# A change to a kernel

A Trainium2 kernel in raw Bass. Each change is traced through the code before it is run; then its result is given, and at the end why.

## The inputs

The reference program's inputs, by name, type and shape:

~~~text
L0_attn_x: float32 [1, 4096, 512]
L0_attn_w_qkv: float32 [1536, 512]
L0_attn_w_out: float32 [512, 512]
L0_attn_w_c1: float32 [128, 512]
L0_attn_w_c2: float32 [1, 128]
L0_ffn_w_gate: int8 [512, 2048]
L0_ffn_w_up: int8 [512, 2048]
L0_ffn_w_down: int8 [2048, 512]
L0_ffn_s_gate: float32 [2048]
L0_ffn_s_up: float32 [2048]
L0_ffn_s_down: float32 [512]
~~~

## The kernel

This version passes the check below. Parts that the changes do not touch are left out, as marked.

~~~python
from contextlib import ExitStack
import concourse.bass as bass
from concourse import mybir
F32 = mybir.dt.float32
F16 = mybir.dt.float16
BF16 = mybir.dt.bfloat16
I32 = mybir.dt.int32
ALU = mybir.AluOpType
ACT = mybir.ActivationFunctionType
AX = mybir.AxisListType
P = 128
EMB = 512
HEADS = 16
HEAD_DIM = EMB // HEADS
HALF = HEAD_DIM // 2
# ... lines 16 to 20 left out
KC = EMB // P
TILE = 512
NB = TILE // P
# ... lines 24 to 31 left out
def done(kind, instruction, steps=1):
    instruction.then_inc(kind[0], steps)
def wait(kind, eng, tile, n):
    sem, per_tile = kind
    value = tile * per_tile + (n + 1)
    if isinstance(value, int) and value <= 0:
        return
    eng.wait_ge(sem, value)
def free_view(ap, dims, offset=0):
    return bass.AP(ap.tensor, ap.offset + offset, [list(ap.ap[0])] + [list(d) for d in dims])
def build(nc, x, xT, w_qkvT, w_outT, w_gate, w_up, w_down, s_gate, s_up, s_down, rope, mask_mid, mask_first, unit,
# ... lines 43 to 48 left out
    with ctx:
# ... lines 50 to 53 left out
        wqkv = sb("wqkv", [P, KC, 3 * EMB], F32)
# ... lines 55 to 82 left out
        v_own = sb("v_own", [P, NB, HEADS, 2, HEAD_DIM], F16)
# ... lines 84 to 87 left out
        v_scale = sb("v_scale", [P, 2], F32)
# ... lines 89 to 131 left out
        bank = [ctx.enter_context(nc.psum_tensor(f"bank{i}", [P, 512], F32)) for i in range(8)]
        bank32 = [b[:, :] for b in bank]
        S_BANKS, O_BANK = (4, 6, 5), 7
# ... lines 135 to 140 left out
        DOWN_BANKS = (5, 7)
        FIRST_PARTS = (2, 2, 1, 1)
        LAST_HALVES = (slice(0, EMB // 2), slice(EMB // 2, EMB))
        LAST_BANKS = (6, 7)
        def ev(name, per_tile):
            return sem(name), per_tile
        v_done = ev("v_done", NB)
# ... lines 148 to 160 left out
        proj_done = ev("proj_done", NB)
        v_high = ev("v_high", NB)
# ... lines 163 to 170 left out
        x_summed = ev("x_summed", 8)
        o_product = ev("o_product", 12)
        o_first_kept = ev("o_first_kept", 2)
        o_summed = ev("o_summed", 16)
        front_o_added = ev("front_o_added", 4)
# ... lines 176 to 181 stand in the diff
        rope_read = ev("rope_read", NB)
        rope_done = ev("rope_done", NB)
# ... lines 184 to 193 left out
        v_low = ev("v_low", NB)
        o_kept = ev("o_kept", STEPS // 2)
        down_read = ev("down_read", NB)
        ln2_chain = ev("ln2_chain", 4 * NB)
        y_ready = ev("y_ready", NB)
        proj_read = ev("proj_read", NB)
# ... lines 200 to 240 left out
        def wait_qkT(eng, a, j):
            if isinstance(a, int) and a == 0:
                for half in range(FIRST_PARTS[j]):
                    eng.wait_ge(first_qkT_in[j][half], 32)
# ... lines 245 to 251 left out
        def wait_x1T(eng, f, half):
            wait(x1T_in[half], eng, f, 31)
        def wait_xT(eng, a, j):
            if isinstance(a, int) and a == 0 and j < 2:
                for k in range(KC):
                    eng.wait_ge(first_xT_in[k], 16)
            else:
                wait(xT_in[j], eng, a - 1 if j < 2 else a, 15)
# ... lines 260 to 270 left out
        def x_sums(i):
            flat = (ffn_tmp[:, :, :].rearrange("p a n -> p (a n)"), probs[:, :, :, :].rearrange("p a h c -> p (a h c)"))[i]
            return flat.rearrange("p (s k t) -> p s k t", s=4, k=KC // 2)
        def x_quarters(i):
            low, high = slice(0, KC // 2), slice(KC // 2, KC)
            front, back = xT_sb[:, 2 * i, :, :], xT_sb[:, 2 * i + 1, :, :]
            return front[:, low, :], front[:, high, :], back[:, low, :], back[:, high, :]
        def w_quarters():
            low, high = slice(0, KC // 2), slice(KC // 2, KC)
            even, odd = slice(0, EMB), slice(EMB, 2 * EMB)
            return wqkv[:, low, even], wqkv[:, low, odd], wqkv[:, high, even], wqkv[:, high, odd]
        HALF_EMB = EMB // 2
        SWAPPED = 4 * P
        def o_quarters(i):
            front, back = (o_rows[:, 2 * i + b, :].rearrange("p (k t) -> p k t", k=KC) for b in range(2))
            low, high = slice(0, KC // 2), slice(KC // 2, KC)
# ... lines 287 to 292 left out
        def out_quarters():
            low, high = slice(0, KC // 2), slice(KC // 2, KC)
            left, right = slice(0, HALF_EMB), slice(HALF_EMB, EMB)
            return wout[:, low, left], wout[:, low, right], wout[:, high, left], wout[:, high, right]
        def added_out(n):
            home = (wg, wu)[n // 2]
            return home[:, n % 2 * (KC // 2):(n % 2 + 1) * (KC // 2), 0:SWAPPED].bitcast(F32)
        def o_places(i):
            return tuple(bank32[b][:, 0:HALF_EMB] for b in ((0, 1, 4, 6), (2, 3, 4, 6))[i])
        def o_kept_products(i):
            flat = (ffn_tmp[:, :, :].rearrange("p a n -> p (a n)"), probs[:, :, :, :].rearrange("p a h c -> p (a h c)"))
            first, third, fourth, second = [flat[part == 3 if i == 0 else part != 3][:, at * HALF_EMB:(at + 1) * HALF_EMB]
                                            for part, at in enumerate(((0, 1, 2, 0), (1, 2, 3, 3))[i])]
            return first, second, third, fourth
        def o_kept_rows(i):
            first, second, third, fourth = o_kept_products(i)
            return (free_view(first, [[2 * HALF_EMB, 2], [1, HALF_EMB]]), free_view(third, [[HALF_EMB, 2], [1, HALF_EMB]]))
# ... lines 310 to 314 left out
        SUM_BACK = (5, 5)
        SUM_BACK_LEFT = (6, 6)
# ... lines 317 to 322 stand in the diff
        def proj_bank(j):
            return bank32[FIRST_PROJ_BANKS[j]]
        def s_bank(s, ffn):
            return bank32[S_BANKS[s % 3] if ffn or s >= 3 else FIRST_S_BANKS[s]]
# ... lines 327 to 343 left out
        def low_operands(j, i, ffn):
# ... lines 345 to 348 left out
            high = free_view(qk_split[j % 2][:, z, 0, 0, part], [[P, HEADS], [0, 2], [1, HALF]])
# ... lines 350 to 372 left out
        def _(sp):
            def load_xT(a, j, ffn=True):
                wait(*((pv_done, sp, a - 1, STEPS - 1) if ffn else (v_done, sp, a - 1, j)))
# ... lines 376 to 381 left out
            def turn_qk(a, j, sides=range(2)):
                if j == 2 and not (isinstance(a, int) and a == 0):
                    for half in range(2):
                        wait_x1T(sp, a - 1, half)
# ... lines 386 to 394 left out
            def first_turn_qk(j):
                wait_qk_low(sp, 0, j)
                sp.sem_inc(passed, 1)
                heads = HEADS // FIRST_PARTS[j]
                for part in range(FIRST_PARTS[j]):
                    for z in range(2):
                        at = (z * HEADS + part * heads) * P
                        sp.dma_start_transpose(turned_block(z, j)[:, part * heads:(part + 1) * heads, :],
                                               split_flat[j % 2][:, at:at + heads * P]).then_inc(first_qkT_in[j][part], 16)
# ... lines 404 to 411 left out
            def cross_v(a, j):
                wait(v_low, sp, a, j)
                for src, dst, b in ((slice(0, WINDOW), slice(WINDOW, P), j), (slice(WINDOW, P), slice(0, WINDOW), j + 1)):
                    sp.dma_start(v_cross[dst, b, :, :, :].rearrange("p h z d -> p (h z d)"),
                                 v_own[src, j, :, :, :].rearrange("p h z d -> p (h z d)")).then_inc(v_cross_in[j][0], 16)
# ... lines 417 to 420 left out
            def turn_probs(a, s, ffn):
                wait(pv_done, sp, a, s - (4 if ffn else FIRST_TURNED))
                sp.sem_inc(passed, 1)
                if ffn and s in (2, 3):
                    wait(ln2_chain, sp, a - 2, 4 * s)
# ... lines 426 to 437 left out
            for k in range(KC):
                sp.dma_start(wqkv[:, k, 0:EMB], w_src[:, k, 0:EMB]).then_inc(wq_even_in[k], 16)
            for k in range(KC):
                sp.dma_start(wqkv[:, k, EMB:2 * EMB], w_src[:, k, EMB:2 * EMB]).then_inc(wq_odd_in[k], 16)
# ... lines 442 to 444 left out
            sp.dma_start(wqkv[:, :, 2 * EMB:], w_src[:, :, 2 * EMB:]).then_inc(wv_in, 16)
            sp.dma_start(next_xT.rearrange("p (k s) -> p k s", k=KC),
                         xT.rearrange("(k p) s -> p k s", p=P)[:, :, TILE:2 * TILE]).then_inc(next_xT_in, 16)
            sp.dma_start(sdown[:, :], s_down.to_broadcast([P, EMB])).then_inc(sdown_in, 16)
            sp.dma_start(wout[:, :, :], w_outT.rearrange("(k p) n -> p k n", p=P)).then_inc(wout_in, 16)
            sp.dma_start(x1[:, :, :], x[0:TILE, :].rearrange("(b p) n -> p b n", p=P)).then_inc(first_rows_in, 16)
            def first():
# ... lines 452 to 472 left out
            def body(t, attn, ffn, more, first_x1=False):
                a, f = t, t - 1
                if attn:
# ... lines 476 to 495 left out
                    wait(proj_done, sp, a, NB - 1)
# ... lines 497 to 508 left out
        def _(pool):
# ... lines 510 to 516 left out
            def split_probs(a, s, ffn):
                wait(probs_high, pool, a, s)
                place = split_place(s, ffn)
# ... lines 520 to 534 left out
            def sum_second_x():
                sums = x_sums(1)
                front_low, front_high, back_low, back_high = x_quarters(1)
# ... lines 538 to 540 left out
                pool.tensor_tensor(sums[:, 0, :, :], back_low, back_high, ALU.add).then_inc(x_summed[0], 1)
                pool.tensor_tensor(sums[:, 2, :, :], front_low, back_low, ALU.subtract).then_inc(x_summed[0], 1)
                pool.wait_ge(x_summed[0], 1)
                pool.tensor_tensor(sums[:, 1, :, :], sums[:, 0, :, :], front_low, ALU.subtract).then_inc(x_summed[0], 1)
                pool.wait_ge(x_summed[0], 3)
                pool.tensor_tensor(sums[:, 3, :, :], front_high, sums[:, 1, :, :], ALU.subtract).then_inc(x_summed[0], 1)
# ... lines 547 to 560 left out
            def add_out_weights(a, f, n):
                low_left, low_right, high_left, high_right = out_quarters()
                if n == 0:
                    wait(up_done, pool, f, 3)
                    last = pool.tensor_tensor(added_out(2), high_right, low_right, ALU.subtract)
                elif n == 1:
                    wait(out_weights_added, pool, a - 1, 0)
                    last = pool.tensor_tensor(added_out(1), added_out(2), low_left, ALU.add)
                elif n == 2:
                    wait(out_weights_added, pool, a - 1, 1)
                    last = pool.tensor_tensor(added_out(3), high_left, added_out(1), ALU.subtract)
# ... lines 572 to 577 stand in the diff
                    wait(up_done, pool, f, 7)
                    wait(o_kept, pool, a, 3)
                    last = pool.tensor_tensor(added_o(0, 0), back_low, back_high, ALU.add)
                elif n == 1:
                    last = pool.tensor_tensor(added_o(0, 2), front_low, back_low, ALU.subtract)
                elif n == 2:
                    wait(front_o_added, pool, a - 1, 0)
                    last = pool.tensor_tensor(added_o(0, 1), added_o(0, 0), front_low, ALU.subtract)
                else:
# ... lines 587 to 594 stand in the diff
                                                    src.rearrange("(k p) n -> p k n", p=P)[:, :, columns]), 16)
            def split_low(a, j, ffn, parts=range(4)):
                for i in parts:
                    wait(qk_high, pool, a, 4 * j + i)
                    last = pool.tensor_tensor(*low_operands(j, i, ffn), ALU.subtract)
# ... lines 600 to 603 left out
            def rope_sums(a, j, ffn):
                place = rope_place(j, ffn)
                wait(rope_read, pool, a, j)
                pool.tensor_tensor(place[0], place[0], place[1], ALU.subtract)
                done(rope_done, pool.tensor_tensor(place[2], place[2], place[3], ALU.add))
# ... lines 609 to 612 left out
            def first():
# ... lines 614 to 629 left out
                    pool.wait_ge(first_probsT_in[i], 16 * STEPS // FIRST_TURNED)
                wait(pv_done, pool, a, STEPS - 5)
# ... lines 632 to 640 stand in the diff
                for j in range(2, NB):
                    keep_x1(a, j, ffn)
            def body(t, attn, ffn, more, loads=False):
# ... lines 644 to 647 left out
                for s in range(STEPS):
# ... lines 649 to 656 left out
                    if loads and s in (6, 8, 10, 12):
# ... lines 658 to 661 left out
                        part = slice((s // 2 - 3) * STEPS // 4, (s // 2 - 2) * STEPS // 4)
# ... lines 663 to 665 left out
                    split_probs(a, STEPS - 1, ffn)
                split_fuse(f, STEPS - 1)
# ... lines 668 to 675 stand in the diff
                    done(rstd2, pool.tensor_tensor(rstd[:, i:i + 1], mean_var[:, i, 1:2], half_power[:, :], ALU.pow))
# ... lines 677 to 684 stand in the diff
                body(t, True, True, True)
            body(NT - 1, True, True, False)
            body(NT, False, True, False)
        @block.tensor
        def _(pe):
            def product(dst, pairs):
                for i, (lhsT, rhs) in enumerate(pairs):
                    last = pe.matmul(dst, lhsT, rhs, start=(i == 0), stop=(i == len(pairs) - 1))
                return last
# ... lines 694 to 698 left out
            def project_even(a, j, ffn, early=False, parts=range(KC)):
# ... lines 700 to 702 left out
                elif early:
                    wait(*((v_low, pe, a - 1, 2) if j == 0 else (proj_read, pe, a - 1, 0)))
                elif ffn:
                    wait(*((proj_read, pe, a - 1, 2 * j + 1) if j < 2 else (rope_read, pe, a, j - 2)))
# ... lines 707 to 711 left out
            def project_odd(a, j, ffn, early=False, parts=range(KC)):
                if parts[0] == 0 and early:
                    wait(*((v_low, pe, a - 1, 2) if j == 0 else (v_low, pe, a - 1, 3)))
# ... lines 715 to 723 left out
            def project_pair(a, i, first=False):
                front_even, front_odd, back_even, back_odd = pair_banks(i)
                front_low, front_high, back_low, back_high = x_quarters(i)
                low_even, odd_less_even, high_even, high_odd = w_quarters()
                sums, turn = x_sums(i), turn_of(i)
                def quarter(dst, lhsT, rhs):
                    return product(dst, [(lhsT[:, k, :], rhs[:, k, :]) for k in range(KC // 2)])
                for j in (2 * i, 2 * i + 1):
                    wait_xT(pe, a, j)
                if i == 0:
                    wait(proj_read, pe, a - 1, NB - 1)
                elif first:
                    wait(proj_read, pe, a - 1, 1)
                else:
                    wait(down_read, pe, a - 2, NB - 1)
                done(first_product, quarter(front_even, front_low, low_even))
                if first:
                    project_o(a - 1, NB - 1, False)
                    wait(proj_read, pe, a - 1, 2)
                wait(x_summed, pe, a - 1, 3)
# ... lines 744 to 749 stand in the diff
                done(seventh_product, quarter(back_odd, sums[:, 2, :, :], w_sums[:, 1, :, :]))
                wait(first_kept, pe, a - 1, turn)
                done(second_product, quarter(front_even, front_high, high_even))
                wait(pair_summed, pe, a - 1, 7 * turn + 1)
                done(qk_done, quarter(front_odd, sums[:, 3, :, :], high_odd))
                done(qk_done, quarter(back_even, back_high, w_sums[:, 2, :, :]))
            def project_v(a, j, ffn, parts=range(KC)):
                if parts[0]:
                    pass
                elif not ffn:
                    if j == 0:
                        pe.wait_ge(wv_in, 16)
                    elif j == NB - 1:
                        wait(rope_read, pe, a, j)
                    else:
                        wait(probs_ready, pe, a, j)
                else:
                    wait(rope_read, pe, a, j // 2)
# ... lines 768 to 773 stand in the diff
                if not ffn:
                    if s == 0:
                        pe.wait_ge(consts_ready, 1)
                    elif s < 3:
                        wait(rope_read, pe, a, 1)
                    elif s in (4, 5):
                        wait(rope_read, pe, a, 2)
                    elif s >= 3:
# ... lines 782 to 804 left out
            def weigh_v(a, s, ffn):
# ... lines 806 to 810 left out
                if s == 0:
                    wait(v_low, pe, a, NB - 1 if ffn else 0)
                elif s % 2 == 0 and s:
                    wait(o_kept, pe, a, pair - 1)
                dst = bank32[O_BANK][:, (s % 2) * 2 * P:(s % 2 + 1) * 2 * P]
# ... lines 816 to 833 left out
            def project_o_pair(a, i):
                front_left, front_right, back_left, back_right = o_places(i)
                front_low, front_high, back_low, back_high = o_quarters(i)
                low_left, low_right, high_left, high_right = out_quarters()
                added = front_o_added if i == 0 else back_o_added
                def quarter(dst, lhsT, rhs):
                    return product(dst, [(lhsT[:, k, :], rhs[:, k, :]) for k in range(KC // 2)])
# ... lines 841 to 862 left out
            def spread_maximum(a):
                wait(xmax_found, pe, a - 1, 0)
                wait(proj_read, pe, a, 1)
                done(xmax_spread, pe.matmul(bank32[0][:, 0:P], free_view(next_max[:, :], [[0, P]]), unit_rows[:, :],
                                            start=True, stop=True))
            def down(f, j, attn):
# ... lines 869 to 878 left out
                for cols in LAST_HALVES if ending else (slice(0, EMB),):
                    dst = bank32[LAST_BANKS[LAST_HALVES.index(cols)] if ending else DOWN_BANKS[j % 2]]
# ... lines 881 to 895 left out
            def first():
# ... lines 897 to 929 left out
                for s in range(8, STEPS):
# ... lines 931 to 938 left out
                        project_o(a, 2, ffn)
# ... lines 940 to 949 stand in the diff
                    project_v(a, NB - 1, ffn)
                for s in range(STEPS):
                    gate_bank, up_bank = bank32[2 * (s % 2)], bank32[2 * (s % 2) + 1]
                    rows = slice(0, TILE)
                    if s == 0 and not attn:
                        wait(columns_in, pe, f - 1, 31)
                        wait(proj_read, pe, f, 1)
# ... lines 957 to 959 left out
                    if s == 0:
                        pe.wait_ge(wffn_in, 2 * 16)
                        for half in range(2):
                            wait_x1T(pe, f, half)
# ... lines 964 to 967 left out
                    elif attn:
                        wait(v_low, pe, a, 2 * s + 1)
                    elif s == 1:
                        wait(proj_read, pe, f, 3)
# ... lines 972 to 990 left out
                for j in range(NB):
# ... lines 992 to 1001 stand in the diff
            def copy(dst, src, scale=1.0):
                return act.activation(dst, src, ACT.Copy, scale=scale)
            def keep_fuse_high(f, s):
                wait(fused, act, f, s)
                done(fuse_high, copy(fuse[:, s, 0, :], ffn_tmp[:, s % 2, :]))
# ... lines 1007 to 1012 left out
            def split_high(a, j, ffn, parts=range(4)):
                wait(rope_done, act, a, j)
                if j >= 2:
                    wait_qkT(act, a, j - 2)
                for i in parts:
                    z, odd = i // 2, i % 2
                    src = free_view(rope_place(j, ffn)[2 * odd], [[HALF, HEADS], [0, 2], [1, HALF]], z * EMB // 2)
                    twice = slice(0, 2) if z == 0 else slice(0, 4, 2)
                    done(qk_high, copy(qk_split[j % 2][:, z, :, twice, odd * HALF:(odd + 1) * HALF], src))
            def keep_v(a, j, ffn):
                if ffn:
                    wait(proj_done, act, a - 1, j)
                if j == 0 and not ffn:
                    act.wait_ge(v_setup, V_SETUP_STEPS)
# ... lines 1027 to 1032 stand in the diff
                copy(v_cross[0:WINDOW, 0, :, :, :].rearrange("p h z d -> p (h z d)"),
                     v_cross[0:WINDOW, NB, :, :, :].rearrange("p h z d -> p (h z d)"), carry_scale[0:WINDOW, :])
            def keep_first(a, i):
                wait(first_product, act, a - 1, turn_of(i))
                if i:
                    wait(ln2_chain, act, a - 2, 4 * 2)
                done(first_kept, copy(kept_products(i)[0], pair_banks(i)[0]))
            def keep_o_first(a, i):
                wait(o_product, act, a - 1, 6 * i + O_FIRST)
                wait(*((probs_low, act, a, STEPS - 2) if i else (fuse_low, act, a - 1, STEPS - 2)))
                done(o_first_kept, copy(o_kept_products(i)[0], o_places(i)[0]))
            def squares(dst, src, unused):
                act.activation(unused, src, ACT.Square, accum_out=dst).then_inc(v_setup, 1)
# ... lines 1046 to 1054 left out
            def keep_probs_high(a, s, ffn):
                if s == 0 and ffn:
                    wait(v_done, act, a, NB - 1)
# ... lines 1058 to 1065 left out
            def first():
# ... lines 1067 to 1089 left out
                split_high(a + 1, 1, True)
                keep_first(a + 1, 1)
# ... lines 1092 to 1103 stand in the diff
                    keep_v(a, NB - 1, ffn)
                    exponentials(a, 1, ffn)
# ... lines 1106 to 1124 left out
                if attn:
                    for i in range(2):
                        keep_o_first(a, i)
# ... lines 1128 to 1134 stand in the diff
                    act.dma_start(dst, x1[:, j, :]).then_inc(y_moved[j], 16)
                if more:
# ... lines 1137 to 1146 left out
            for src, dst in ((s_gate, s_raw[:, 0:STEPS]), (s_up, s_raw[:, STEPS:2 * STEPS])):
                act.dma_start(dst, src).then_inc(const_in, 16)
# ... lines 1149 to 1152 left out
        def _(dve):
            def rope_products(a, j, ffn, parts=range(4), paired=False):
                even, odd = qk_banks(j, ffn)
                heads = [[HALF, 2 * HEADS], [1, HALF]]
# ... lines 1157 to 1163 left out
                place = rope_place(j, ffn)
# ... lines 1165 to 1170 left out
            def rope_sums(a, j, ffn):
                place = rope_place(j, ffn)
                wait(rope_read, dve, a, j)
                dve.tensor_tensor(place[0], place[0], place[1], ALU.subtract)
                done(rope_done, dve.tensor_tensor(place[2], place[2], place[3], ALU.add))
# ... lines 1176 to 1180 left out
            def sum_second(a, i):
                first, second, fourth = kept_products(i)
# ... lines 1183 to 1185 left out
            def sum_fourth(a, i):
                first, second, fourth = kept_products(i)
# ... lines 1188 to 1190 left out
            def sum_back_odd(a, i):
                first, second, fourth = kept_products(i)
# ... lines 1193 to 1206 left out
            def sum_back_even(a, i):
                back_even = pair_banks(i)[2]
                wait(qk_done, dve, a, 2 * i + 1)
                done(pair_summed, dve.tensor_tensor(back_even, back_even, kept_products(i)[1], ALU.add))
            def rope_front(a, i):
# ... lines 1212 to 1214 left out
                sum_front_odd(a, i)
                if i:
# ... lines 1217 to 1224 stand in the diff
                rope_products(a, 2 * i + 1, True, paired=True)
            def add_back_o(a, n):
                front_low, front_high, back_low, back_high = o_quarters(1)
                if n == 0:
                    wait(o_kept, dve, a, STEPS // 2 - 2)
                    last = dve.tensor_tensor(added_o(1, 2), front_low, back_low, ALU.subtract)
                elif n == 1:
# ... lines 1232 to 1240 left out
            def sum_o_second(a, i):
                first, second, third, fourth = o_kept_products(i)
                wait(o_first_kept, dve, a - 1, i)
                wait(*((fuse_low, dve, a - 1, STEPS - 1) if i else (probs_low, dve, a, STEPS - 2)))
                wait(o_product, dve, a - 1, 6 * i + O_SIXTH)
                done(o_summed, dve.tensor_tensor(second, o_places(i)[2], first, ALU.add))
            def sum_o_third(a, i):
                first, second, third, fourth = o_kept_products(i)
# ... lines 1249 to 1252 left out
            def sum_o_fourth(a, i):
                first, second, third, fourth = o_kept_products(i)
                wait(*((probs_low, dve, a, STEPS - 1) if i else (fuse_low, dve, a - 1, STEPS - 1)))
                wait(o_product, dve, a - 1, 6 * i + O_FIFTH)
# ... lines 1257 to 1266 left out
            def add_front_left(a, i):
                wait(o_product, dve, a - 1, 6 * i + O_SECOND)
# ... lines 1269 to 1274 left out
            def add_back_left(a, i):
                wait(o_product, dve, a - 1, 6 * i + O_FOURTH)
# ... lines 1277 to 1283 left out
            def add_front_right(a, i):
                wait(proj_done, dve, a, 2 * i + 1)
                wait_o_sum(dve, a, i, SUM_FRONT)
                done(proj_read, add_to_rows(x_rows[:, 2 * i, HALF_EMB:], o_places(i)[1]), 2)
            def split_v(a, j, ffn):
                wait(v_high, dve, a, j)
                done(v_low, dve.scalar_tensor_tensor(out=v_own[:, j, :, 1, :],
# ... lines 1291 to 1296 stand in the diff
                wait(sum_inverted, dve, a, s)
                inverse = free_view(inv_sum[:, s % 2, :], [[1, HG], [0, P]])
                wait(probs_low, dve, a, s - 2 if ffn else s - 4)
                units = s_bank(s, ffn).rearrange("p (h c) -> p h c", h=HG)
                done(probs_ready, dve.scalar_tensor_tensor(out=probs_place(s, ffn), in0=units, scalar=2.0 ** PROB_BITS,
                                                            in1=inverse, op0=ALU.mult, op1=ALU.mult))
# ... lines 1303 to 1335 left out
            def add_x(a, j, ffn):
                wait(proj_done, dve, a, j)
# ... lines 1338 to 1340 left out
            def moments(chain, tile, first, rows, i):
                done(chain, dve.bn_stats(stats[:, i, :], rows))
                wait(chain, dve, tile, first)
                dve.memset(wait_taker[:, :], 0.0)
                done(chain, dve.bn_aggr(mean_var[:, i, :], stats[:, i, :]))
                wait(chain, dve, tile, first + 1)
# ... lines 1347 to 1351 left out
            def start_x1(a, j, ffn):
                wait(proj_read, dve, a, j)
# ... lines 1354 to 1363 left out
            def start_y(f, j):
                scaled, rows_y, i = y[:, j % 2, :], x1[:, j, :], 2 + j % 2
                wait(down_done, dve, f, j)
                if j >= 2:
                    wait(ln2_chain, dve, f, 4 * (j - 2))
# ... lines 1369 to 1373 left out
                wait(ln2_chain, dve, f, 4 * j)
                moments(ln2_chain, f, 4 * j + 1, rows_y, i)
            def start_last_y(f):
                j = NB - 1
                i = 2 + j % 2
                wait(ln2_chain, dve, f, 4 * (j - 2))
                for half, cols in enumerate(LAST_HALVES):
# ... lines 1381 to 1387 left out
                    dve.wait_ge(last_half_read, 2 * half + 1)
                    dve.tensor_tensor(rows_y, scaled, rows_y, ALU.add).then_inc(last_half_read, 1)
                    dve.wait_ge(last_half_read, 2 * half + 2)
                    last = dve.bn_stats(stats[:, 2 + half, :], rows_y)
                done(ln2_chain, last, 2)
                wait(ln2_chain, dve, f, 4 * j + 1)
                dve.memset(wait_taker[:, :], 0.0)
                done(ln2_chain, dve.bn_aggr(mean_var[:, i, :], stats[:, 2:4, :].rearrange("p a n -> p (a n)")))
                wait(ln2_chain, dve, f, 4 * j + 2)
                done(ln2_chain, dve.tensor_scalar(mean_var[:, i, 1:2], mean_var[:, i, 1:2], EPS, None, ALU.add))
            def finish_y(f, j):
                rows_y, i = x1[:, j, :], 2 + j % 2
                wait(rstd2, dve, f, j)
                done(y_ready, dve.tensor_scalar(rows_y, rows_y, mean_var[:, i, 0:1], rstd[:, i:i + 1],
                                                 ALU.subtract, ALU.mult))
# ... lines 1403 to 1407 left out
            def sum_x(a, f):
# ... lines 1409 to 1411 left out
                for i in range(2):
                    front_low, front_high, back_low, back_high = x_quarters(i)
                    done(x_summed, dve.tensor_tensor(x_sums(i)[:, 0, :, :], back_low, back_high, ALU.add))
                for i in range(2):
                    front_low, front_high, back_low, back_high = x_quarters(i)
                    dve.wait_ge(x_summed[0], n + i - 3)
                    done(x_summed, dve.tensor_tensor(x_sums(i)[:, 1, :, :], x_sums(i)[:, 0, :, :], front_low, ALU.subtract))
                for i in range(2):
                    front_low, front_high, back_low, back_high = x_quarters(i)
                    done(x_summed, dve.tensor_tensor(x_sums(i)[:, 2, :, :], front_low, back_low, ALU.subtract))
                for i in range(2):
                    front_low, front_high, back_low, back_high = x_quarters(i)
                    dve.wait_ge(x_summed[0], n + i - 1)
# ... lines 1425 to 1448 left out
            def start_tables(a):
                dve.wait_ge(tables_in, (a + 1) * 16)
                flat = tables[:, :, :, :].rearrange("p b c i -> p (b c i)")
                done(tables_scaled, dve.tensor_scalar(flat, flat, qk_scale[:, 1:2], None, ALU.mult))
                wait(tables_scaled, dve, a, 0)
# ... lines 1454 to 1465 left out
            def carry_keys(a):
                wait(scale_chain, dve, a - 1, 7)
                wait_qkT(dve, a - 1, NB - 1)
                done(k_carried, dve.tensor_scalar(before, keysT[:, :, NB, WINDOW:P], carry_scale[:, :], None, ALU.mult))
# ... lines 1470 to 1480 left out
            def first():
# ... lines 1482 to 1517 left out
                carry_keys(a + 1)
# ... lines 1519 to 1522 left out
                rope_products(a + 1, 0, True)
# ... lines 1524 to 1536 stand in the diff
                take_x1(a, 3, ffn)
# ... lines 1538 to 1542 left out
                sum_back_odd(a + 1, 1)
                split_x1(a, 3, ffn)
# ... lines 1545 to 1555 stand in the diff
                    split_v(a, 2, ffn)
                    weights(a, 0, ffn)
                    split_v(a, NB - 1, ffn)
# ... lines 1559 to 1565 left out
                if attn:
# ... lines 1567 to 1599 left out
                    if more:
# ... lines 1601 to 1603 left out
                        split_x1(a, j, ffn)
                start_y(f, 0)
# ... lines 1606 to 1623 stand in the diff
                    rope_front(a + 1, 0)
                    sum_second(a + 1, 1)
# ... lines 1626 to 1632 stand in the diff
            def last_body(t):
                front(t, False, False)
                start_last_y(t - 1)
                finish_y(t - 1, NB - 2)
                finish_y(t - 1, NB - 1)
            def first_v_bounds():
# ... lines 1639 to 1644 left out
                dve.tensor_scalar(roots, roots, 2.0 ** 64, 2.0 ** -40, ALU.mult, ALU.max).then_inc(v_setup, 1)
                dve.reciprocal(v_ratio[:, 0:1], power[:, 1:2]).then_inc(v_setup, 1)
            def first_v_scale():
                dve.wait_ge(v_setup, 6)
                dve.scalar_tensor_tensor(out=wider[:, :], in0=power[:, 3:4], scalar=0.125, in1=v_ratio[:, 0:1],
                                         op0=ALU.mult, op1=ALU.mult).then_inc(v_setup, 1)
                dve.wait_ge(v_setup, 7)
                dve.reciprocal(v_ratio[:, 1:2], wider[:, :])
                dve.tensor_scalar(v_ratio[:, 0:1], wider[:, :], 2.0 ** -PROB_BITS, None, ALU.mult).then_inc(v_setup, 1)
                dve.wait_ge(v_setup, 8)
                dve.tensor_tensor(v_scale[:, :], qk_scale[:, 0:2], v_ratio[:, :], ALU.mult).then_inc(v_setup, 1)
                dve.wait_ge(v_setup, V_SETUP_STEPS)
                dve.tensor_copy(first_unscale[:, :], v_scale[:, 0:1]).then_inc(v_setup, 1)
# ... lines 1658 to 1752 left out
~~~

## The check

Each version is built for the chip and then run in the instruction-level simulator with its race detector on. The run must end, and the outputs must be finite and agree with the reference within bounds. A version can fail by a data race, a semaphore race, a deadlock, NaN or inf, wrong values, a read of memory that it has not written, or a refusal by the build. The simulator fills memory that was never written with NaN and refuses most reads of bytes that still belong to an earlier tile. The race detector takes semaphore waits and drains, with what follows from them, as order. Queue order serves between TensorE's matmuls and transposes, except in the row-tile case below; on another engine it does not order a compute instruction's write after an earlier compute instruction's read, whatever the distance. It also counts as data races, when nothing orders them, two engines on one PSUM bank and 32-partition quadrant, reads included; two matmuls from different row tiles of one tiling mode into one bank and quadrant; and two Pool instructions in which different Q7 cores both read or both write the same 16 partitions, the cores being counted from each operand's start partition. A wait on an engine's compute instruction covers its earlier compute instructions. Most reads of SBUF or PSUM bytes last written under another tensor's name are refused, padding included.

## Change 1, to the kernel above

~~~diff
--- before.py
+++ after.py
@@ -176,6 +176,10 @@
         back_o_added = ev("back_o_added", 4)
         out_weights_added = ev("out_weights_added", 4)
         columns_in = ev("columns_in", 32)
+        v_weights_added = ev("v_weights_added", 4)
+        v_product = ev("v_product", 6)
+        v_first_kept = ev("v_first_kept", 1)
+        v_summed = ev("v_summed", 7)
         w_summed = sem("w_summed")
         k_carried = ev("k_carried", 1)
         tables_scaled = ev("tables_scaled", 1)
@@ -317,6 +321,16 @@
         SUM_FRONT = (7, 7)
         def wait_o_sum(eng, a, i, place):
             wait(o_summed, eng, a - 1, 8 * i + place[i])
+        def v_quarters():
+            low, high = slice(0, KC // 2), slice(KC // 2, KC)
+            left, right = slice(2 * EMB, 2 * EMB + HALF_EMB), slice(2 * EMB + HALF_EMB, 3 * EMB)
+            return wqkv[:, low, left], wqkv[:, low, right], wqkv[:, high, left], wqkv[:, high, right]
+        def v_places():
+            return tuple(bank32[b][:, 0:HALF_EMB] for b in (4, 6, 3, 1))
+        def v_kept_products():
+            return y[:, 1, 0:HALF_EMB], y[:, 1, HALF_EMB:], y[:, 0, 0:HALF_EMB], y[:, 0, HALF_EMB:]
+        V_SUM_SECOND, V_SUM_FOURTH, V_SUM_FRONT_LEFT, V_SUM_THIRD, V_SUM_BACK_RIGHT, V_SUM_BACK_LEFT, V_SUM_FRONT_RIGHT = range(7)
+        V_HALVES = ((0, 0, V_SUM_FRONT_LEFT), (1, 1, V_SUM_FRONT_RIGHT), (2, 0, V_SUM_BACK_LEFT), (3, 1, V_SUM_BACK_RIGHT))
         O_FIRST, O_SEVENTH, O_SECOND, O_SIXTH, O_FIFTH, O_FOURTH = range(6)
         def v_bank(j, ffn):
             return bank32[(V_BANKS if ffn else FIRST_V_BANKS)[j]]
@@ -572,6 +586,15 @@
                 else:
                     last = pool.tensor_tensor(added_out(0), low_right, low_left, ALU.subtract)
                 done(out_weights_added, last)
+            def add_v_weights(a):
+                low_left, low_right, high_left, high_right = v_quarters()
+                wait(proj_done, pool, a - 1, NB - 1)
+                done(v_weights_added, pool.tensor_tensor(added_out(2), high_right, low_right, ALU.subtract))
+                wait(v_weights_added, pool, a - 2, 0)
+                done(v_weights_added, pool.tensor_tensor(added_out(1), added_out(2), low_left, ALU.add))
+                wait(v_weights_added, pool, a - 2, 1)
+                done(v_weights_added, pool.tensor_tensor(added_out(3), high_left, added_out(1), ALU.subtract))
+                done(v_weights_added, pool.tensor_tensor(added_out(0), low_right, low_left, ALU.subtract))
             def add_front_o(a, f, n):
                 front_low, front_high, back_low, back_high = o_quarters(0)
                 if n == 0:
@@ -587,8 +610,8 @@
                     wait(front_o_added, pool, a - 1, 2)
                     last = pool.tensor_tensor(added_o(0, 3), front_high, added_o(0, 1), ALU.subtract)
                 done(front_o_added, last)
-            def reload_columns(a):
-                wait(proj_done, pool, a, NB - 1)
+            def reload_columns(a, more):
+                wait(*((v_done, pool, a + 1, 1) if more else (proj_done, pool, a, NB - 1)))
                 pool.sem_inc(passed, 1)
                 for src, dst, columns in ((w_gate, wg, slice(0, 2 * SWAPPED)), (w_up, wu, slice(0, SWAPPED))):
                     done(columns_in, pool.dma_start(dst[:, :, columns],
@@ -632,9 +655,11 @@
                 for src, dst in ((w_gate, wg), (w_up, wu)):
                     pool.dma_start(dst[:, :, :], src.rearrange("(k p) n -> p k n", p=P)).then_inc(wffn_in, 16)
                 sum_w(3)
+                rope_sums(a + 1, 0, True)
                 split_low(a + 1, 0, True, range(2))
                 invert_deviation1(a, 2)
                 split_low(a + 1, 0, True, range(2, 4))
+                rope_sums(a + 1, 1, True)
                 for j in range(2):
                     keep_x1(a, j, ffn)
                 invert_deviation1(a, 3)
@@ -668,8 +693,10 @@
                 if attn:
                     for j in range(NB):
                         invert_deviation1(a, j)
-                        if j == 1:
-                            reload_columns(a)
+                        if j == 1 and not more:
+                            reload_columns(a, more)
+                    if more:
+                        add_v_weights(a + 1)
                 for j in range(NB):
                     i = 2 + j % 2
                     wait(ln2_chain, pool, f, 4 * j + 3)
@@ -677,8 +704,12 @@
                     if attn and j >= 2:
                         for kept in range(2 * j - 4, 2 * j - 2):
                             keep_x1(a, kept, ffn)
+                    if more and j == 2:
+                        reload_columns(a, more)
                 if more:
+                    rope_sums(a + 1, 0, ffn)
                     split_low(a + 1, 0, ffn)
+                    rope_sums(a + 1, 1, ffn)
             first()
             body(1, True, True, True, True)
             with pool.Fori(2, NT - 1) as t:
@@ -744,6 +775,8 @@
                 pe.wait_ge(w_summed, 3)
                 done(sixth_product, quarter(back_even, sums[:, 1, :, :], w_sums[:, 0, :, :]))
                 pe.wait_ge(w_summed, 4)
+                if i == 0:
+                    wait(v_low, pe, a, 1)
                 done(fifth_product, quarter(front_odd, sums[:, 0, :, :], odd_less_even))
                 if first:
                     wait(proj_read, pe, a - 1, NB - 1)
@@ -768,6 +801,28 @@
                 last = qkv(j, 2, v_bank(j, ffn), parts)
                 if parts[-1] == KC - 1:
                     done(v_done, last)
+            def project_v_pair(a):
+                front_left, front_right, back_left, back_right = v_places()
+                front_low, front_high, back_low, back_high = x_quarters(0)
+                low_left, low_right, high_left, high_right = v_quarters()
+                sums = x_sums(0)
+                def quarter(dst, lhsT, rhs):
+                    return product(dst, [(lhsT[:, k, :], rhs[:, k, :]) for k in range(KC // 2)])
+                for j in range(2):
+                    wait_xT(pe, a, j)
+                wait(proj_read, pe, a - 1, NB - 1)
+                done(v_product, quarter(front_left, front_low, low_left))
+                wait(x_summed, pe, a - 1, 7)
+                wait(v_weights_added, pe, a - 2, 3)
+                done(v_product, quarter(back_right, sums[:, 2, :, :], added_out(2)))
+                wait(v_first_kept, pe, a - 2, 0)
+                done(v_product, quarter(front_left, front_high, high_left))
+                done(v_product, quarter(back_left, sums[:, 1, :, :], added_out(1)))
+                done(v_product, quarter(front_right, sums[:, 0, :, :], added_out(0)))
+                wait(v_summed, pe, a - 2, V_SUM_SECOND)
+                done(v_product, quarter(back_left, back_high, added_out(3)))
+                wait(v_summed, pe, a - 2, V_SUM_FOURTH)
+                done(v_done, quarter(front_right, sums[:, 3, :, :], high_right), 2)
             def scores(a, s, ffn):
                 b, g = s // NG, s % NG
                 dst = s_bank(s, ffn)
@@ -940,10 +995,10 @@
                     if s == 14:
                         project_v(a + 1, 0, True)
                 project_pair(a + 1, 1, True)
+                project_v(a + 1, 1, True)
             def body(t, attn, ffn, more):
                 a, f = t, t - 1
                 if attn:
-                    project_v(a, 1, ffn)
                     project_v(a, 2, ffn)
                     scores(a, 0, ffn)
                     scores(a, 1, ffn)
@@ -992,10 +1047,11 @@
                     down(f, j, attn)
                     if more and j == 1:
                         spread_maximum(a)
+                    if more and j == 2:
+                        project_v_pair(a + 1)
                 if more:
                     for i in range(2):
                         project_pair(a + 1, i)
-                    project_v(a + 1, 0, ffn)
             bodies(pe, first, body)
         @block.scalar
         def _(act):
@@ -1027,6 +1083,19 @@
                 wait(v_done, act, a, j)
                 done(v_high, copy(v_own[:, j, :, 0, :], v_bank(j, ffn).rearrange("p (h d) -> p h d", h=HEADS),
                                   v_scale[:, 1:2]))
+            def keep_v_first(a):
+                wait(v_product, act, a - 2, O_FIRST)
+                wait(ln2_chain, act, a - 2, 4 * 1)
+                done(v_first_kept, copy(v_kept_products()[0], v_places()[0]))
+            def keep_v_pair(a):
+                wait(proj_done, act, a - 1, 1)
+                for place, half, summed in V_HALVES:
+                    wait(v_summed, act, a - 2, summed)
+                    heads = slice(half * HEADS // 2, (half + 1) * HEADS // 2)
+                    last = copy(v_own[:, place // 2, heads, 0, :], v_places()[place].rearrange("p (h d) -> p h d", d=HEAD_DIM),
+                                v_scale[:, 1:2])
+                    if half:
+                        done(v_high, last)
             def carry_v(a):
                 wait(scale_chain, act, a - 1, 7)
                 wait_v_cross(act, a - 1, NB - 1)
@@ -1092,12 +1161,12 @@
                 carry_v(a + 1)
                 for j in range(2, NB):
                     split_x1_high(a, j, ffn)
+                for j in range(2):
+                    keep_v(a + 1, j, True)
             def body(t, attn, ffn, more):
                 a, f = t, t - 1
                 if attn:
-                    keep_v(a, 0, ffn)
                     split_high(a, 2, ffn)
-                    keep_v(a, 1, ffn)
                     keep_v(a, 2, ffn)
                     split_high(a, 3, ffn)
                     exponentials(a, 0, ffn)
@@ -1128,7 +1197,11 @@
                     for j in range(NB):
                         split_x1_high(a, j, ffn)
                 for j in range(NB):
+                    if more and j == 1:
+                        keep_v_first(a + 1)
                     if more and j == 2:
+                        keep_v_pair(a + 1)
+                    if more and j == NB - 1:
                         keep_first(a + 1, 0)
                     wait(y_ready, act, f, j)
                     dst = out[bass.ds(f * TILE + j * P, P), :]
@@ -1217,8 +1290,10 @@
                     sum_back_even(a, i)
                 wait(pair_summed, dve, a - 1, 7 * turn_of(i) + 5)
                 rope_products(a, 2 * i, True, range(2, 4), paired=True)
-                rope_sums(a, 2 * i, True)
-                if i == 0:
+                if i:
+                    wait(rope_done, dve, a, 1)
+                    rope_sums(a, 2 * i, True)
+                else:
                     sum_back_even(a, i)
             def rope_back(a, i):
                 wait(pair_summed, dve, a - 1, 7 * turn_of(i) + 6)
@@ -1291,6 +1366,46 @@
                                                       in0=v_bank(j, ffn).rearrange("p (h d) -> p h d", h=HEADS),
                                                       scalar=v_scale[:, 1:2], in1=v_own[:, j, :, 0, :],
                                                       op0=ALU.mult, op1=ALU.subtract))
+            def sum_v(a, places):
+                first, second, third, fourth = v_kept_products()
+                front_left, front_right, back_left, back_right = v_places()
+                for place in places:
+                    if place == V_SUM_SECOND:
+                        wait(v_first_kept, dve, a - 2, 0)
+                        wait(v_product, dve, a - 2, O_SIXTH)
+                        last = dve.tensor_tensor(second, back_left, first, ALU.add)
+                    elif place == V_SUM_FOURTH:
+                        wait(v_product, dve, a - 2, O_FIFTH)
+                        wait(v_summed, dve, a - 2, V_SUM_SECOND)
+                        wait(ln2_chain, dve, a - 2, 4 * 2)
+                        last = dve.tensor_tensor(fourth, front_right, second, ALU.add)
+                    elif place == V_SUM_FRONT_LEFT:
+                        wait(v_product, dve, a - 2, O_SECOND)
+                        last = dve.tensor_tensor(front_left, front_left, first, ALU.add)
+                    elif place == V_SUM_THIRD:
+                        last = dve.tensor_tensor(third, back_right, second, ALU.add)
+                    elif place == V_SUM_BACK_RIGHT:
+                        wait(v_summed, dve, a - 2, V_SUM_THIRD)
+                        last = dve.tensor_tensor(back_right, back_right, fourth, ALU.add)
+                    elif place == V_SUM_BACK_LEFT:
+                        wait(v_product, dve, a - 2, O_FOURTH)
+                        wait(v_summed, dve, a - 2, V_SUM_THIRD)
+                        last = dve.tensor_tensor(back_left, back_left, third, ALU.add)
+                    else:
+                        wait(v_done, dve, a, 1)
+                        last = dve.tensor_tensor(front_right, front_right, fourth, ALU.add)
+                    done(v_summed, last)
+            def split_v_pair(a):
+                for place, half, summed in V_HALVES:
+                    j = place // 2
+                    heads = slice(half * HEADS // 2, (half + 1) * HEADS // 2)
+                    wait(v_high, dve, a, j)
+                    last = dve.scalar_tensor_tensor(out=v_own[:, j, heads, 1, :],
+                                                    in0=v_places()[place].rearrange("p (h d) -> p h d", d=HEAD_DIM),
+                                                    scalar=v_scale[:, 1:2], in1=v_own[:, j, heads, 0, :],
+                                                    op0=ALU.mult, op1=ALU.subtract)
+                    if half:
+                        done(v_low, last)
             def weights(a, s, ffn):
                 wait(exp_done, dve, a, s)
                 done(sum_inverted, dve.reciprocal(inv_sum[:, s % 2, :], row_sum[:, s % 2, :]))
@@ -1524,13 +1639,11 @@
                 keep_o(a, STEPS // 2 - 2)
                 for j in range(2):
                     finish_x1(a, j, ffn)
-                rope_sums(a + 1, 0, True)
                 dve.wait_ge(v_setup, V_SETUP_STEPS + 1)
                 take_x1(a, 2, ffn)
                 start_x1(a, 2, ffn)
                 keep_o(a, STEPS // 2 - 1)
                 rope_products(a + 1, 1, True)
-                rope_sums(a + 1, 1, True)
                 split_x1(a, 0, ffn)
                 split_x1(a, 1, ffn)
                 finish_x1(a, 2, ffn)
@@ -1545,11 +1658,11 @@
                 rope_front(a + 1, 1)
                 rope_back(a + 1, 1)
                 rope_sums(a + 1, NB - 1, True)
+                for j in range(2):
+                    split_v(a + 1, j, True)
             def front(t, more, attn=True):
                 a, f, ffn = t, t - 1, True
                 if attn:
-                    for j in range(2):
-                        split_v(a, j, ffn)
                     for s in range(2):
                         maxima(a, s, ffn)
                         bias(a, s)
@@ -1606,18 +1719,22 @@
                 if more:
                     sum_x(a + 1, f)
                     next_scales(a, ffn)
+                    carry_keys(a + 1)
+                    start_tables(a + 1)
                 for j in range(1, NB - 1):
                     start_y(f, j)
                     finish_y(f, j - 1)
+                if more:
+                    sum_v(a + 1, range(7))
             def back(t, more):
                 a, f, ffn = t, t - 1, True
+                finish_y(f, NB - 2)
+                if more:
+                    split_v_pair(a + 1)
                 start_y(f, NB - 1)
-                finish_y(f, NB - 2)
                 if more:
                     sum_second(a + 1, 0)
                     sum_fourth(a + 1, 0)
-                    carry_keys(a + 1)
-                    start_tables(a + 1)
                 finish_y(f, NB - 1)
                 if more:
                     sum_back_odd(a + 1, 0)
@@ -1626,7 +1743,6 @@
                     rope_back(a + 1, 0)
                     sum_fourth(a + 1, 1)
                     sum_back_odd(a + 1, 1)
-                    rope_sums(a + 1, 1, True)
                     rope_front(a + 1, 1)
                     rope_back(a + 1, 1)
                     rope_sums(a + 1, NB - 1, True)
~~~

### Trace

1. The diff, in order.
- New events: `v_weights_added` (4 per tile), `v_product` (6), `v_first_kept` (1), `v_summed` (7).
- `v_quarters`, `v_places` (banks 4, 6, 3, 1, columns 0:256), `v_kept_products` (halves of `y[:,1]` and `y[:,0]`).
- Pool: `add_v_weights`; `reload_columns` waits on `v_done` when `more`; it moves to j == 2; `rope_sums` for j = 0, 1 moves to Pool.
- PE: `project_v_pair(a + 1)` after `down(f, 2)`; a `v_low` wait before the fifth product; `project_v(…, 0)` and `project_v(…, 1)` leave the body.
- ACT: `keep_v_first`, `keep_v_pair`; `keep_first(a + 1, 0)` moves to j == 3.
- DVE: `sum_v`, `split_v_pair`; `carry_keys`, `start_tables`, `finish_y(f, 2)` move earlier; `rope_front(…, 1)` waits on `rope_done`.

2. Algebra. Write A11 = front_low, A12 = front_high, A21 = back_low, A22 = back_high. The sums are S0 = A21+A22, S1 = S0−A11, S2 = A11−A21, S3 = A12−S1. The weights are added2 = B22−B12, added1 = added2+B11, added3 = B21−added1, added0 = B12−B11. The products are P1 = A11·B11, P7 = S2·added2, P2 = A12·B21, P6 = S1·added1, P5 = S0·added0, P4 = A22·added3, P3 = S3·B22. `second` = P1+P6, `fourth` = second+P5, `third` = second+P7. The outputs are P1+P2, P3+fourth, P4+third, P7+fourth, which is the correct Winograd form. The `O_*` indices match issue order: 0 first, 1 seventh, 2 second, 3 sixth, 4 fifth, 5 fourth.

3. Counts. `v_done` gets 2 from the pair, then one each for j = 2 and 3, giving 4 per tile. The first pair is for tile 2, made in `body(1)`, and every new event uses `a - 2`, so index 0 is right. The last pair is for tile NT-1. `v_high` and `v_low` get one per j after the second half. `V_HALVES` places 1 and 3 have half 1, so two increments come from the pair.

4. Is the chain inside the pair a cycle? PE issues first, ACT keeps it, PE goes on through fifth, DVE computes SECOND, PE issues fourth, DVE computes FOURTH, PE issues P3, DVE finishes. In ACT, `keep_v_first` follows `y_ready` 0, which needs only `finish_y(f, 0)` in DVE's j = 1 trip. `keep_v_pair` follows `y_ready` 1, made by `finish_y(f, 1)` before `sum_v`. Pool's `add_v_weights` stands before its j loop and needs only `proj_done(a, 3)`. No cycle.

5. Does Pool's later loop block? At j = 2 it needs `ln2_chain(f, 11)` from `start_y(f, 2)`, which is in `front`, and signals rstd2 before `keep_x1` and the reload. `finish_y(f, 2)` in `back` is therefore fed. Any dependency of `keep_x1` on outgoing rows 0 and 1 meets ACT past `keep_v_first`, which needs only PE's first product and the completed add of `start_y(f, 1)`. At j = 3 `start_y(f, 3)` comes after `split_v_pair`, fed by ACT's `keep_v_pair`. It advances.

6. Races in `y`. ACT writes `y[:,1,0:256]` after `ln2_chain` of f, step 4, the completed add of `start_y(f, 1)`. FOURTH waits for step 8 before touching `y[:,0]`. Could `start_y(f, 3)` overwrite `y[:,1]` while a sum still reads it? DVE queue order would not serve. However, `split_v_pair` waits `v_high`, and ACT reached that only after `wait(v_summed, act, a - 2, summed)` with index 6; the path DVE to ACT to DVE orders it.

7. Reads after writes in `sum_v`. FOURTH waits SECOND. THIRD and FRONT_LEFT come behind that wait. BACK_RIGHT waits THIRD, which covers FOURTH's write as well and the earlier read of bank 1. BACK_LEFT and FRONT_RIGHT have PE's products through `O_FOURTH` and `v_done`. All operands are F32, one PSUM input each, which is legal.

8. Bank sharing during the pair. Bank 4: ACT copy, then PE after `v_first_kept`, DVE after `O_SECOND`, ACT after FRONT_LEFT. Bank 3: PE rewrites after SECOND. Bank 6: PE rewrites after FOURTH. Bank 1: one product, then DVE. DVE's splits wait `v_high(a, j)`, so ACT has left both of that j's banks. Entry: banks 1, 3, 4, 6 were held by `o_places`; `wait(proj_read, pe, a - 1, NB - 1)` covers those readers. The neighbouring `down` uses 5 and 7.

9. Exit: which bank does `project_pair(a + 1, 0)` touch before `v_low(a, 1)`? `pair_banks` is not printed. Pair 0 waits no `down_read`, so it should keep off 5 and 7; V's banks leave 0 and 2 for the two products ahead of the new wait, `front_even` and `back_even`. That is consistent with an order 0, 1, 2, 3. Later products are behind the wait, including pair 1's.

10. Weight scratch. `added_out` lies in columns 0:512 of `wg` and `wu`. Its out-projection readers are done by `proj_done(a, 3)`; added1 waits index 0, added3 waits index 1. PE waits index 3, covering all. The reload waits `v_done(a + 1, 1)`, issued after every product that reads scratch. `body(NT - 1)` still reloads at j == 1 on `proj_done`.

11. `v_own` and scale. `keep_v_pair` waits `proj_done(a - 1, 1)`, as the old `keep_v` did for j = 1. `v_scale` for the new tile is made by `next_scales` before `sum_v`, so the `v_summed` wait carries it, provided that function writes it as before.

12. `rope_sums` on Pool. `rope_done` 0 and 1 come from Pool; 2 comes from DVE only after `wait(rope_done, dve, a, 1)`, so increments keep their order. Does Pool stall between? `split_low(a + 1, 0)` needs ACT's `split_high(a + 1, 0)`, which needs only `rope_done` 0. In `back`, `sum_second(a + 1, 1)` precedes `rope_back(a + 1, 0)`, so ACT's `keep_first(…, 1)` cannot sit behind `split_high(…, 1)`. In `first`, Pool's `invert_deviation1(a, 2)` needs `start_x1(a, 2)`, which DVE reaches before its new wait.

13. Removed waits. Gate step 0 uses banks 0 and 1 behind `v_low(a, 1)`, now met early. PE's earlier `project_v(a, 2)` waits `rope_read(a, 1)`, covering pair 0's readers. Scores' waits for s = 0, 1 are partly left out.

14. `carry_keys` and `start_tables` run earlier on DVE. `tables_in` comes from a transfer whose place is left out; no printed line ties it to `y`.

15. Weighing: no fault follows from the printed lines. The riskiest new access is PE's `project_pair` entering V's banks, closed by `wait(v_low, pe, a, 1)` given the bank order inferred in step 9. Next is `y[:,1]` reuse, closed by the `v_high` wait. The forecast is a pass, with a PSUM race at an unseen bank table as the main doubt.

Verdict before the run: it passes the check (chance of passing: 74 in 100).

### Result

The version deadlocked.

~~~text
DeadlockException: Deadlock detected!
simulate(): machine quiescent with 7 timeline(s) still parked — deadlock:
  Core 0: DVE waits for PE, PE waits for DVE.
  The program has branches, so an instruction said to be still to come may never run.
  Core 0: DVE is stuck at I-7091 (TensorTensor, kernel.py:1376): v_product (Sem133) is 1 and must be >= 4. PE I-3493 (Matmult, kernel.py:723) adds 1 on each pass of its loop, and PE is stuck in that loop at I-3495; 5 more instructions would add to it.
  Core 0: PE is stuck at I-3495 (EventSemaphore, just before kernel.py:723): x_summed (Sem124) is 12 and must be >= 16. DVE I-7829 (TensorTensor, kernel.py:1529) would add 1, but comes 480 instructions after I-7091, where DVE is stuck; 7 more instructions would add to it.
  Core 0: SP is stuck at I-365 (EventSemaphore, just before kernel.py:407): qk_low (Sem141) is 8 and must be >= 9. PL I-1051 (TensorTensor, kernel.py:622) would add 1, but comes 15 instructions after I-1026, where PL is stuck; 7 more instructions would add to it.
  Core 0: PL is stuck at I-1026 (EventSemaphore, just before kernel.py:617): v_done (Sem100) is 8 and must be >= 10. PE I-2347 (Matmult, kernel.py:728) adds 1 on each pass of its loop, and PE is stuck in that loop at I-3495; 4 more instructions would add to it.
  Core 0: ACT is stuck at I-5747 (Activation, kernel.py:1059): v_summed (Sem135) is 0 and must be >= 3. DVE I-7091 (TensorTensor, kernel.py:1376) would add 1, but DVE is stuck at it; 13 more instructions would add to it.
~~~

## Trying a fix

PE stands in `project_v_pair(2)` at `wait(x_summed, pe, a - 1, 7)`: 1 * 8 + 8 = 16, while `x_summed` is 12. The count has an offset. The printed sums of the first phase are only the four of `sum_second_x`, giving 4; `sum_x(2, ...)` then adds eight, giving 12. The next increment belongs to the next tile, 480 instructions behind the DVE, which waits for `v_product` 4 (`O_SIXTH`) from the stalled PE. ACT, Pool and SP follow: `v_summed` 3, `v_done` 10, `qk_low` 9. The added index 7 set it off. For tile a, the full count is 8 * (a - 1) + 4, exactly what `project_pair` asks with index 3. The repair can wait for that count; extra increments would disturb the other `x_summed` waits. The other new counts fit their increments.

~~~diff
--- before.py
+++ after.py
@@ -813,5 +813,5 @@
                 wait(proj_read, pe, a - 1, NB - 1)
                 done(v_product, quarter(front_left, front_low, low_left))
-                wait(x_summed, pe, a - 1, 7)
+                wait(x_summed, pe, a - 1, 3)
                 wait(v_weights_added, pe, a - 2, 3)
                 done(v_product, quarter(back_right, sums[:, 2, :, :], added_out(2)))
~~~

Index 3 asks for 12 at tile 2 and 20 at tile 3, which are all the sums of those tiles, so PE reaches the sixth product and releases the DVE, ACT, Pool and SP without losing order on `x_sums(0)`. No count changes. What remains is what the deadlock hid: a PSUM race between `project_pair` and V's banks, whose table is not printed, or a scratch race in `wg` and `wu`. The printed waits appear to cover both. Chance of passing: 77 in 100.

The patched version passed the check.

The pass confirms the cause: with index 3 the waits met and nothing behind them failed, neither the feared PSUM race nor a scratch race. The patched version was not run on a chip. This is a cure: the wait still covers every sum that the pair reads, adds no order and gives up no part of the change. That the first phase adds only four rests partly on left-out lines; 12 in the message bears it out.

## Why change 1 failed

What decides the case is `value = tile * per_tile + (n + 1)`: the index is an offset into a running count, and it marks the end of a tile only if each earlier tile made its full number of increments. Tile 1 did not.

Before the change, PE read these sums only in `project_pair`, behind index 3. The wait cycle is in the program's own semaphores, so a chip would hang too (not run); the Trainium skill's page "Debugging Trainium Hangs" lists unsatisfiable semaphore waits as a cause.

The trace in hindsight. Step 4 went wrong. It walked the chain as "ACT keeps it, PE goes on through fifth" without evaluating the `x_summed` wait that stands straight after the first product, and closed with "No cycle". Step 3 counted the new events and `v_done`, `v_high` and `v_low`, but not `x_summed`, so an old semaphore with a new index was never counted.

The printed code gave the comparison. `project_pair` uses index 3 for i = 0 and i = 1, and reads up to `sums[:, 3, :, :]` of either; by the count 8 * (a - 1) + 4, index 3 already was the complete set.

Step 5's "It advances" is also false: it presumed that the V pair completes, as `split_v_pair` needs. So is step 15's "no fault follows from the printed lines". The doubt weighed there, a PSUM race at the bank table, did not occur; the patched version has the same bank accesses and passed.

To carry over. When a change adds a wait on an existing counter, add up the increments actually made up to that trip, a short first tile included, and compare with the index older waits use for the same data. An index of per_tile - 1 need not mean "this tile is complete".
